# A change to a kernel

A Trainium2 kernel in raw Bass. Each change is traced through the code before it is run; then its result is given, and at the end why.

## The inputs

From the reference program:

~~~python
kernel_name = 'mk_seq_postln_d1_jaxref_r8_8ce2a7'
~~~

The reference program's inputs, by name, type and shape:

~~~text
L0_attn_x: float32 [8, 256, 256]
L0_attn_Wq1: float32 [256, 256]
L0_attn_Wq2: float32 [256, 256]
L0_attn_Wk: float32 [256, 256]
L0_attn_Wv: float32 [256, 256]
L0_attn_Wlam: float32 [256, 16]
L0_attn_Wo: float32 [256, 256]
L0_ffn_router_weight: float32 [8, 256]
L0_ffn_sh_gate: float32 [1024, 256]
L0_ffn_sh_up: float32 [1024, 256]
L0_ffn_sh_down: float32 [256, 1024]
L0_ffn_r_gate: float32 [128, 256]
L0_ffn_r_up: float32 [128, 256]
L0_ffn_r_down: float32 [256, 128]
~~~

## The kernel

This version passes the check below. Parts that the changes do not touch are left out, as marked.

~~~python
from contextlib import ExitStack
import concourse.bass as bass
from concourse import mybir
P = 128
B, T, D = 8, 256, 256
HEADS = 16
HEAD_DIM = D // HEADS
QHEADS = 2 * HEADS
INTER, MOE_INTER, ROUTED = 1024, 128, 8
TT = T // P
DK = D // P
FF_UNITS = (INTER + MOE_INTER) // P
SHARED_UNITS = INTER // P
QK_BLOCKS = 3 * D // P
Q_BLOCKS = 2 * D // P
QK_JOBS = QK_BLOCKS // 2
BLOCK_HEADS = P // HEAD_DIM
PROJ_COLS = 4 * D + HEADS
Q_PARTS = (0, 0, 0, 1, 1, 2)
K_PARTS = (0, 1, 2, 0, 1, 0)
SLOTS = len(Q_PARTS)
K_RUNS = ((5, 1), (3, 2), (0, 3))
STACK_LOADS = SLOTS + len(K_RUNS)
STACK_ROWS = SLOTS * HEAD_DIM
MAX_PARTS = 2
GROUPS = 8
# ... lines 27 to 49 stand in the diff
W_ROUTER = W_OUT + 1
SCALE = float(HEAD_DIM) ** -0.5
NEG = -3.0e38
EPS = 1e-5
RSQRT_SEED = float(0x5F3759DF - 0x400000)
F32 = mybir.dt.float32
F32R = mybir.dt.float32r
BF16 = mybir.dt.bfloat16
I32 = mybir.dt.int32
# ... lines 59 to 61 left out
def build_layer(nc, x, xT, w_proj, w_out, w_gu, w_down, w_router, out):
    with ExitStack() as ctx:
        def sb(name, shape, dt=F32):
            return ctx.enter_context(nc.sbuf_tensor(name, shape, dt))
        def sem(name):
            return ctx.enter_context(nc.semaphore(name))
# ... lines 68 to 76 left out
        xt_raw = sb("xt_raw", [P, DK, T])
        xt_hi, xt_lo = sb("xt_hi", [P, DK, T], F32R), sb("xt_lo", [P, DK, T], F32R)
        parts = sb("parts", [P, 3, QK_BLOCKS, T], BF16)
        rest = sb("rest", [P, QK_JOBS, 2 * T])
# ... lines 81 to 88 left out
        yv = sb("yv", [P, GROUPS, T])
        recip = sb("recip", [P, 3, HEADS])
        y1 = sb("y1", [P, TT, D])
        y2 = sb("y2", [P, TT, D])
        yT_hi, yT_lo = sb("yT_hi", [P, DK, T], F32R), sb("yT_lo", [P, DK, T], F32R)
        x_in = sb("x_in", [P, TT, D])
        z1 = sb("z1", [P, TT, D])
        x1 = sb("x1", [P, TT, D])
        x1T_hi, x1T_lo = sb("x1T_hi", [P, DK, T], F32R), sb("x1T_lo", [P, DK, T], F32R)
# ... lines 98 to 103 stand in the diff
        h_hi, h_lo = sb("h_hi", [P, FF_UNITS, T], F32R), sb("h_lo", [P, FF_UNITS, T], F32R)
        logitT = sb("logitT", [ROUTED, T])
        top8 = sb("top8", [P, TT, 8])
        comb = sb("comb", [P, 6, TT])
        z2 = sb("z2", [P, TT, D])
        out_t = sb("out_t", [P, TT, D])
        prob_flat = prob[:, :, :, :].rearrange("p a b c -> p (a b c)")
        wp_raw = prob_flat[:, 0:DK * PROJ_COLS].rearrange("p (k n) -> p k n", k=DK)
        wo_raw, wr_raw = z1[:, :, :], z2[:, :, 0:P]
        gu_cols = 2 * FF_UNITS * P
        yv_cols = GROUPS * T
        GU_PIECES = ((1, slice(0, gu_cols), prob_flat[:, DK * PROJ_COLS:DK * PROJ_COLS + gu_cols]),
                     (0, slice(0, yv_cols), yv[:, :, :].rearrange("p g t -> p (g t)")),
                     (0, slice(yv_cols, gu_cols), out_t[:, 0, 0:gu_cols - yv_cols]))
# ... lines 118 to 121 left out
        def proj_chunk(c):
            return slice(c * 2 * P, (c + 1) * 2 * P if c < QK_JOBS else PROJ_COLS)
        ring = [ctx.enter_context(nc.psum_tensor(f"ring{k}", [P, 512], F32)) for k in range(RING)]
        ybank = [ctx.enter_context(nc.psum_tensor(f"ybank{k}", [P, 512], F32)) for k in range(2)]
        misc = ctx.enter_context(nc.psum_tensor("misc", [P, 512], F32))
# ... lines 127 to 138 left out
        xt_hi_done, xt_lo_done = sem("xt_hi_done"), sem("xt_lo_done")
        qk_full, qk_h_done, qk_rest_done, qk_m_done, qk_l_done = (sem(n) for n in ("qk_full", "qk_h_done", "qk_rest_done", "qk_m_done", "qk_l_done"))
        v_full, v_copied, v_done = sem("v_full"), sem("v_copied"), sem("v_done")
        s_full, max_done = sem("s_full"), sem("max_done")
        maxT_full, max_h_done, max_l_done = sem("maxT_full"), sem("max_h_done"), sem("max_l_done")
        t_full, exp_done, causal_done, pv_full, yv_done = (sem(n) for n in ("t_full", "exp_done", "causal_done", "pv_full", "yv_done"))
        y1_full, y2_full, y1_done, y2_done, y_done = (sem(n) for n in ("y1_full", "y2_full", "y1_done", "y2_done", "y_done"))
        yT_full, yT_hi_done, yT_lo_done, wo_full, z1_done = (sem(n) for n in ("yT_full", "yT_hi_done", "yT_lo_done", "wo_full", "z1_done"))
        x1_done, x1T_full, x1T_hi_done, x1T_lo_done, residual_done = (sem(n) for n in ("x1_done", "x1T_full", "x1T_hi_done", "x1T_lo_done", "residual_done"))
        attn_step = sem("attn_step")
        gu_full, gate_th_done, gate_done, h_done, h_hi_done, h_lo_done = (sem(n) for n in ("gu_full", "gate_th_done", "gate_done", "h_done", "h_hi_done", "h_lo_done"))
# ... lines 150 to 160 stand in the diff
        @block.sync
        def _(sp):
            def load_xt(b):
                if not is_first(b):
                    sp.wait_ge(xt_hi_done, b)
                    sp.wait_ge(xt_lo_done, b)
                    own_wait(sp)
                sp.dma_start(xt_raw[:, :, :], xT[b].rearrange("(k p) t -> p k t", p=P)).then_inc(xt_loaded, 16)
            def store_part(b, n, p):
                sp.wait_ge((qk_h_done, qk_m_done, qk_l_done)[p], b * QK_JOBS + n + 1)
# ... lines 171 to 176 left out
            def load_stacks(b, p):
                sp.wait_ge(parts_stored[p], (b + 1) * (16 * QK_JOBS))
# ... lines 179 to 185 left out
            def load_max(b):
                for p, made in enumerate((max_h_done, max_l_done)):
                    sp.wait_ge(made, b + 1)
                    sp.dma_start(q_stack[STACK_ROWS + p:STACK_ROWS + p + 1, :, :, :], max_parts[:, p, :]).then_inc(max_loaded, 16)
            def load_x(b):
                if not is_first(b):
# ... lines 192 to 194 left out
            def store_out(b):
                sp.wait_ge(out_done, (b + 1) * TT)
                own_wait(sp)
                sp.dma_start(out[b].rearrange("(t p) d -> p t d", p=P), out_t[:, :, :]).then_inc(out_stored, 16)
            def iteration(i, has_next=True, has_last=True):
                if has_next and not is_first(i):
                    load_xt(i + 1)
                load_x(i)
                if has_next:
                    store_parts(i + 1, range(QK_JOBS - 1))
                load_max(i)
                if has_next:
                    store_parts(i + 1, range(QK_JOBS - 1, QK_JOBS))
                if is_first(i):
                    for n, (units, raw) in enumerate(DOWN_PIECES):
                        sp.dma_start(raw, w_down.rearrange("(n p) d -> p n d", p=P)[:, units, :]).then_inc(wd_loaded[n], 16)
                if has_last:
                    store_out(i - 2)
                if has_next:
# ... lines 214 to 232 left out
            iteration(0, has_last=False)
            iteration(1, has_last=False)
            with sp.Fori(2, B - 1) as i:
                iteration(i)
            iteration(B - 1, has_next=False)
# ... lines 238 to 241 left out
        def _(pool):
            pool.memset(z2[:, :, :], 0.0).then_inc(consts_made, 1)
# ... lines 244 to 247 left out
            pool.memset(ident_b[:, :], 0.0).then_inc(const_step, 1)
            pool.memset(mask_b[:, :], 0.0).then_inc(const_step, 1)
            pool.memset(v_ones[:, :, :, HEAD_DIM:V_COLS], 0.0).then_inc(const_step, 1)
            pool.wait_ge(const_step, 5)
            for m in (ident, ident_b):
                pool.affine_select(out=m[:, :], in_=m[:, :], compare_op=ALU.not_equal, fill=1.0, base=0,
                                   pattern=[[-1, P]], channel_multiplier=1).then_inc(consts_made, 1)
# ... lines 255 to 260 stand in the diff
                for n in jobs:
                    pool.wait_ge(qk_m_done, b * QK_JOBS + n + 1)
                    view = "p (b t) -> p b t"
                    pool.tensor_tensor(parts[:, 2, 2 * n:2 * n + 2, :], rest[:, n, :].rearrange(view, b=2),
                                       parts[:, 1, 2 * n:2 * n + 2, :], ALU.subtract).then_inc(qk_l_done, 1)
            def split_weight(n, lo, raw, hi):
                pool.wait_ge(mlp_w_hi_done, n)
                pool.tensor_tensor(lo, raw, hi.bitcast(F32), ALU.subtract).then_inc(mlp_w_lo_done, 1)
            def h_rests(b, units):
                for n in units:
                    pool.wait_ge(h_hi_done, b * FF_UNITS + n + 1)
                    pool.tensor_tensor(h_lo[:, n, :], h_full[:, n % RING, :], h_hi[:, n, :].bitcast(F32),
                                       ALU.subtract).then_inc(h_lo_done, 1)
            def causal(b, groups):
                for g in groups:
                    first = prob[:, g % RING, 0:2, :].rearrange("p x (h q) -> p (x h) q", h=2)[:, :, 0:P]
                    last = prob[:, g % RING, 2, :].rearrange("p (h q) -> p h q", q=P)
                    for units, v in ((2, first), (3, last)):
                        pool.wait_ge(exp_done, b * T_UNITS + 3 * g + units)
                        own_wait(pool)
                        pool.affine_select(out=v, in_=v, compare_op=ALU.is_ge, fill=0.0, base=0,
                                           pattern=[[0, 4], [1, P]], channel_multiplier=-1).then_inc(causal_done, 1)
            def iteration(i, has_next, has_prev):
                if is_first(i):
# ... lines 285 to 300 stand in the diff
                    for n, (units, raw) in enumerate(DOWN_PIECES):
                        split_weight(W_GATE_UP + n + 1, wd_lo[:, units, :], raw, wd_hi[:, units, :])
            third_parts(0)
            iteration(0, True, False)
            iteration(1, True, True)
            with pool.Fori(2, B - 1) as i:
                iteration(i, True, True)
            iteration(B - 1, False, True)
            h_rests(B - 1, range(FF_UNITS))
        @block.scalar
        def _(act):
            def copy(o, i):
                return nc.scalar.activation(o, i, ACT.Copy)
            def split_xt(b):
                act.wait_ge(xt_loaded, (b + 1) * 16)
                copy(xt_hi[:, :, :], xt_raw[:, :, :]).then_inc(xt_hi_done, 1)
            def first_part(b, n):
                act.wait_ge(qk_full, b * QK_JOBS + n + 1)
                copy(parts[:, 0, 2 * n:2 * n + 2, :], qk_bank(b, n)[:, :].rearrange("p (b t) -> p b t", b=2)).then_inc(qk_h_done, 1)
            def second_part(b, n):
                act.wait_ge(qk_rest_done, b * QK_JOBS + n + 1)
                copy(parts[:, 1, 2 * n:2 * n + 2, :], rest[:, n, :].rearrange("p (b t) -> p b t", b=2)).then_inc(qk_m_done, 1)
            def values(b, t):
                act.wait_ge(v_full, b * TT + t + 1)
                copy(v_ones[:, t, :, 0:HEAD_DIM], ring[1 + t][:, 0:D].rearrange("p (h d) -> p h d", h=HEADS)).then_inc(v_copied, 1)
                act.activation(lam_th[:, t, :], ring[1 + t][:, D:D + HEADS], ACT.Tanh, scale=0.5).then_inc(v_done, 1)
            def max_first(b):
                act.wait_ge(maxT_full, b + 1)
                if not is_first(b):
                    act.wait_ge(max_loaded, b * (16 * MAX_PARTS))
                copy(max_parts[:, 0, :], misc[0:QHEADS, 0:T]).then_inc(max_h_done, 1)
            def exps(b, g, units=range(3)):
                for u in units:
                    act.wait_ge(t_full, b * T_UNITS + 3 * g + u + 1)
                    if u == 0 and g >= RING:
                        act.wait_ge(pv_full, b * GROUPS + g - RING + 1)
                    act.activation(prob[:, g % RING, u, :], ring[u][:, :], ACT.Exp, scale=SCALE).then_inc(exp_done, 1)
            def gate_tanh(b, n):
                act.wait_ge(gu_full, b * FF_UNITS + n + 1)
                if is_first(b) and n == 0:
# ... lines 341 to 343 left out
                act.activation(gate_t[:, n % RING, :], ff[n % 2][:, 0:T], ACT.Tanh, scale=0.5).then_inc(gate_th_done, 1)
# ... lines 345 to 353 left out
                    if n > 0:
                        h_first(b, n - 1)
            def yT_first(b):
                act.wait_ge(yT_full, b + 1)
                copy(yT_hi[:, :, :], misc[:, :].rearrange("p (k t) -> p k t", k=DK)).then_inc(yT_hi_done, 1)
            def residual(b):
                act.wait_ge(x1_done, (b + 1) * TT)
# ... lines 361 to 366 stand in the diff
            def router(b, bank=ff[0]):
                act.wait_ge(logitT_full, b + 1)
                copy(logitT[:, :], bank[0:ROUTED, 0:T]).then_inc(logitT_done, 1)
            def router_exp(b):
                act.wait_ge(router_step, b * ROUTER_STEPS + 1)
                act.activation(comb[:, 1, :], comb[:, 0, :], ACT.Exp).then_inc(top_exp_done, 1)
            def iteration(i, has_next=True, has_prev=True):
                if has_next:
                    split_xt(i + 1)
                    for p in range(2):
                        act.wait_ge(parts_stored[p], (i + 1) * (16 * QK_JOBS))
                for u in range(S_UNITS):
                    if is_first(i) and u == QK_AT[0] + 3:
                        for n, (k, cols, raw) in enumerate(GU_PIECES):
                            split_weight(wg_hi[:, k, cols], raw, wg_loaded[n], mlp_w_hi_done)
# ... lines 382 to 390 stand in the diff
                            router(i - 1)
                        if u == LOGIT_AT + 1:
                            router_exp(i - 1)
                if has_prev and TANH_FIRST:
                    mlp_units(i - 1, FF_LAST_MAX)
                max_first(i)
                if has_prev:
# ... lines 398 to 405 stand in the diff
                if has_prev:
                    h_first(i - 1, FF_MAX[-1])
                exps(i, 1)
# ... lines 409 to 414 stand in the diff
                        split_weight(wd_hi[:, units, :], raw, wd_loaded[n], mlp_w_hi_done)
                if has_prev:
                    residual(i - 1)
                    mlp_units(i - 1, FF_Y0)
                    mlp_units(i - 1, FF_Y1)
                if has_next:
                    values(i + 1, 0)
                yT_first(i)
                if has_prev:
                    mlp_units(i - 1, FF_YT)
                if has_next:
                    values(i + 1, 1)
                if has_prev:
# ... lines 428 to 431 left out
            split_xt(0)
            for c in range(QK_JOBS):
                split_weight(wp_hi[:, :, proj_chunk(c)], wp_raw[:, :, proj_chunk(c)], wp_loaded[c])
                if c > 0:
                    first_part(0, c - 1)
            split_weight(wp_hi[:, :, proj_chunk(QK_JOBS)], wp_raw[:, :, proj_chunk(QK_JOBS)], wp_loaded[QK_JOBS])
            second_part(0, 0)
            first_part(0, QK_JOBS - 1)
            for n in range(1, QK_JOBS):
                second_part(0, n)
            act.wait_ge(consts_made, CONSTS)
            for t in range(TT):
                values(0, t)
            split_weight(wo_hi[:, :, :], wo_raw, wo_loaded)
            split_weight(wr_hi[:, :, :], wr_raw, wr_loaded)
            iteration(0, has_prev=False)
            iteration(1)
# ... lines 449 to 454 stand in the diff
            router_exp(B - 1)
            mlp_units(B - 1, range(1, FF_UNITS))
            residual(B - 1)
            h_first(B - 1, FF_UNITS - 1)
        @block.tensor
        def _(pe):
            def product(o, lhs_hi, lhs_lo, rhs_hi, rhs_lo, first, last):
                pe.matmul(o, lhs_lo, rhs_hi, start=first, stop=False)
                pe.matmul(o, lhs_hi, rhs_lo, start=False, stop=False)
                return pe.matmul(o, lhs_hi, rhs_hi, start=False, stop=last)
            def qk_job(b, n):
                if n == 0:
                    pe.wait_ge(xt_hi_done, b + 1)
                    pe.wait_ge(xt_lo_done, b + 1)
                if is_first(b):
# ... lines 470 to 476 stand in the diff
                    else:
                        pe.wait_ge(z1_done, b - 1)
                for h in range(2):
                    f = slice((2 * n + h) * P, (2 * n + h + 1) * P)
                    for k in range(DK):
                        mm = product(qk_bank(b, n)[:, h * T:(h + 1) * T], wp_hi[:, k, f], wp_lo[:, k, f],
                                     xt_hi[:, k, :], xt_lo[:, k, :], k == 0, k == DK - 1)
                mm.then_inc(qk_full, 1)
            def v_job(b, t):
                q = slice(t * P, (t + 1) * P)
                w = slice(3 * D, PROJ_COLS)
                for k in range(DK):
                    mm = product(ring[1 + t][:, 0:D + HEADS], xt_hi[:, k, q], xt_lo[:, k, q], wp_hi[:, k, w], wp_lo[:, k, w],
# ... lines 490 to 498 left out
            def s_unit(b, u):
                if u == 0:
                    if not is_first(b):
                        pe.wait_ge(exp_done, b * T_UNITS - RING + 1)
                elif u < RING:
# ... lines 504 to 519 left out
            def max_job(b, has_prev):
                pe.wait_ge(max_done, b * S_UNITS + S_UNITS)
                if has_prev:
                    pe.wait_ge(x1T_lo_done, b)
                for t in range(TT):
                    mm = pe.transpose(misc[0:QHEADS, t * P:(t + 1) * P], neg_max[:, t, :], ident[:, :])
# ... lines 526 to 538 left out
                        for j in range(2):
                            n = 2 * g + j
                            mm = pe.matmul(ring[u][:, j * T:(j + 1) * T].rearrange("p (h q) -> p h q", h=2), k_head(rows, n, slice(P, T)),
                                           q_pair(rows, n, slice(P, T)), start=True, stop=True)
                    mm.then_inc(t_full, 1)
            def pv_group(b, g, has_next):
                bank = ybank[g % 2]
# ... lines 546 to 552 stand in the diff
                    pe.wait_ge(y2_done, b * TT)
                for t in range(TT):
                    pe.wait_ge(causal_done, b * (2 * GROUPS) + 2 * g + t + 1)
                    for j in range(4):
                        if t == 0:
                            p = prob[:, g % RING, j // 2, (j % 2) * T:(j % 2 + 1) * T]
                        else:
# ... lines 560 to 562 left out
                mm.then_inc(pv_full, 1)
            def y_jobs(b, t):
                for k, (done, full) in enumerate(((y1_done, y1_full), (y2_done, y2_full))):
                    if t == 0:
                        pe.wait_ge(yv_done, b * GROUPS + (k + 1) * (GROUPS // 2))
                        pe.wait_ge(yv_done, b * GROUPS + GROUPS - 1 + k)
                    else:
                        pe.wait_ge(done, b * TT + t)
# ... lines 571 to 578 stand in the diff
                        mm = pe.transpose(misc[:, k * T + t * P:k * T + (t + 1) * P], y1[:, t, k * P:(k + 1) * P], ident[:, :])
                mm.then_inc(yT_full, 1)
            def wo_job(b):
                pe.wait_ge(yT_hi_done, b + 1)
                pe.wait_ge(yT_lo_done, b + 1)
                pe.wait_ge(y1_done, (b + 1) * TT)
                if is_first(b):
                    pe.wait_ge(w_hi_done, W_OUT)
                    pe.wait_ge(w_lo_done, W_OUT)
                for t in range(TT):
                    q = slice(t * P, (t + 1) * P)
                    for k in range(DK):
                        mm = product(ybank[0][:, t * D:(t + 1) * D], yT_hi[:, k, q], yT_lo[:, k, q], wo_hi[:, k, :], wo_lo[:, k, :],
                                     k == 0, k == DK - 1)
                mm.then_inc(wo_full, 1)
            def x1T_job(b):
                pe.wait_ge(yT_lo_done, b + 1)
                for t in range(TT):
                    pe.wait_ge(x1_done, b * TT + t + 1)
                    for k in range(DK):
                        mm = pe.transpose(misc[:, k * T + t * P:k * T + (t + 1) * P], x1[:, t, k * P:(k + 1) * P], ident[:, :])
                mm.then_inc(x1T_full, 1)
            def gu_units(b, units, router_first=True):
                for n in units:
# ... lines 603 to 615 left out
                    if is_first(b) and n == 0:
# ... lines 617 to 623 left out
            def router_job(b, bank=ff[0]):
                pe.wait_ge(x1T_hi_done, b + 1)
                pe.wait_ge(x1T_lo_done, b + 1)
                if not is_first(b):
# ... lines 628 to 634 left out
            def logit_job(b, bank=ff[1]):
                if not is_first(b):
# ... lines 637 to 642 left out
            def down(bank, t, units, first, last):
                for n in units:
                    q = slice(t * P, (t + 1) * P)
                    mm = product(bank[:, t * D:(t + 1) * D], h_hi[:, n, q], h_lo[:, n, q], wd_hi[:, n, :], wd_lo[:, n, :],
                                 n == first, n == last)
                return mm
            def shared_chunk(b, c, bank=ff[1]):
# ... lines 650 to 653 left out
                elif bank is not ff[1]:
# ... lines 655 to 666 left out
            def iteration(i, has_next=True, has_prev=True, has_last=True):
                pe.wait_ge(stack_loaded, (i + 1) * (16 * STACK_LOADS))
                for u in range(S_UNITS):
                    s_unit(i, u)
                    if has_next and u in QK_AT:
                        qk_job(i + 1, QK_AT.index(u))
                    if has_last and u in SHARED_AT:
                        shared_chunk(i - 2, SHARED_AT.index(u))
                    if has_prev and u == X1T_AT:
                        x1T_job(i - 1)
                    if has_prev and u == ROUTER_AT:
                        router_job(i - 1)
                    if has_last and u == ROUTED_AT:
                        routed_job(i - 2)
                    if has_prev and u == LOGIT_AT:
                        logit_job(i - 1)
                if has_prev:
                    gu_units(i - 1, FF_LAST_MAX)
                max_job(i, has_prev)
                if has_prev:
                    gu_units(i - 1, FF_MAX)
                pe.wait_ge(max_loaded, (i + 1) * (16 * MAX_PARTS))
                for g in range(GROUPS + 2):
                    if g < GROUPS:
# ... lines 691 to 696 stand in the diff
                if has_prev:
                    gu_units(i - 1, FF_Y0)
                y_jobs(i, 1)
                if has_prev:
# ... lines 701 to 707 stand in the diff
                    v_job(i + 1, 1)
                wo_job(i)
            for n in range(QK_JOBS):
                qk_job(0, n)
            pe.wait_ge(w_hi_done, W_PROJ)
            pe.wait_ge(w_lo_done, W_PROJ)
            for t in range(TT):
                v_job(0, t)
            pe.wait_ge(consts_made, CONSTS)
            iteration(0, has_prev=False, has_last=False)
            iteration(1, has_last=False)
# ... lines 719 to 721 left out
            iteration(B - 1, has_next=False)
# ... lines 723 to 727 left out
            router_job(B - 1, ybank[1])
            gu_units(B - 1, range(0, 1), router_first=False)
            logit_job(B - 1, ybank[0])
# ... lines 731 to 735 left out
        def _(dve):
            def stepper(semaphore, done):
                count = [done]
                def step(ins):
                    count[0] = count[0] + 1
                    ins.then_inc(semaphore, 1)
                def settle():
# ... lines 743 to 762 stand in the diff
                for t in range(TT):
# ... lines 764 to 774 stand in the diff
            def qk_rest(b, n):
                dve.wait_ge(qk_h_done, b * QK_JOBS + n + 1)
                dve.tensor_tensor(rest[:, n, :].rearrange("p (b t) -> p b t", b=2), qk_bank(b, n)[:, :].rearrange("p (b t) -> p b t", b=2),
                                  parts[:, 0, 2 * n:2 * n + 2, :], ALU.subtract).then_inc(qk_rest_done, 1)
            def row_max(b, u):
                dve.wait_ge(s_full, b * S_UNITS + u + 1)
                if u < QHEADS // 4:
# ... lines 782 to 787 left out
            def max_second(b):
                dve.wait_ge(max_h_done, b + 1)
                dve.tensor_tensor(max_parts[:, 1, :], misc[0:QHEADS, 0:T], max_parts[:, 0, :], ALU.subtract).then_inc(max_l_done, 1)
            def mlp_unit(b, n):
                dve.wait_ge(gate_th_done, b * FF_UNITS + n + 1)
                dve.scalar_tensor_tensor(gate_t[:, n % RING, :], gate_t[:, n % RING, :], 1.0, ff[n % 2][:, 0:T], ALU.add,
                                         ALU.mult).then_inc(gate_done, 1)
# ... lines 795 to 797 left out
                dve.scalar_tensor_tensor(h_full[:, n % RING, :], gate_t[:, n % RING, :], 0.5, ff[n % 2][:, T:2 * T], ALU.mult,
                                         ALU.mult).then_inc(h_done, 1)
            def evacuate_pv(b, g):
                dve.wait_ge(pv_full, b * GROUPS + g + 1)
                dve.tensor_copy(yv[:, g, :], ybank[g % 2][:, 0:T]).then_inc(yv_done, 1)
            def normalize_y(b, t, step, settle):
# ... lines 804 to 808 left out
                step(dve.reciprocal(recip[:, 0, :], heads(ybank[0])[:, :, HEAD_DIM]))
                dve.wait_ge(y2_full, b * TT + t + 1)
                step(dve.reciprocal(recip[:, 1, :], heads(ybank[1])[:, :, HEAD_DIM]))
                settle()
                step(dve.tensor_tensor(recip[:, 2, :], recip[:, 1, :], lam[:, t, :], ALU.mult))
                view = "p (h d) -> p h d"
                dve.tensor_tensor(y1[:, t, :].rearrange(view, h=HEADS), heads(ybank[0])[:, :, 0:HEAD_DIM], wide(recip[:, 0, :]),
                                  ALU.mult).then_inc(y1_done, 1)
                settle()
                dve.tensor_tensor(y2[:, t, :].rearrange(view, h=HEADS), heads(ybank[1])[:, :, 0:HEAD_DIM], wide(recip[:, 2, :]),
                                  ALU.mult).then_inc(y2_done, 1)
                dve.wait_ge(y1_done, b * TT + t + 1)
                dve.wait_ge(y2_done, b * TT + t + 1)
                dve.tensor_tensor(y1[:, t, :], y1[:, t, :], y2[:, t, :], ALU.subtract).then_inc(y_done, 1)
            def yT_second(b):
                dve.wait_ge(yT_hi_done, b + 1)
                dve.tensor_tensor(yT_lo[:, :, :], misc[:, :].rearrange("p (k t) -> p k t", k=DK), yT_hi[:, :, :].bitcast(F32),
                                  ALU.subtract).then_inc(yT_lo_done, 1)
            def add_input(b):
                dve.wait_ge(wo_full, b + 1)
                dve.wait_ge(x_loaded, (b + 1) * 16)
                dve.tensor_tensor(z1[:, :, :], ybank[0][:, :].rearrange("p (t d) -> p t d", t=TT), x_in[:, :, :], ALU.add).then_inc(z1_done, 1)
                dve.wait_ge(z1_done, b + 1)
            def x1T_second(b):
                dve.wait_ge(x1T_hi_done, b + 1)
                dve.tensor_tensor(x1T_lo[:, :, :], misc[:, :].rearrange("p (k t) -> p k t", k=DK), x1T_hi[:, :, :].bitcast(F32),
                                  ALU.subtract).then_inc(x1T_lo_done, 1)
            def router_top(b, step, bank=ff[1]):
# ... lines 837 to 841 left out
                step(dve.tensor_tensor(comb[:, 0, :], top8[:, :, 1], top8[:, :, 0], ALU.subtract))
            def router_sum(b, step, settle):
                dve.wait_ge(top_exp_done, b + 1)
                step(dve.tensor_scalar(comb[:, 2, :], comb[:, 1, :], 1.0, None, ALU.add))
                settle()
                step(dve.reciprocal(comb[:, 3, :], comb[:, 2, :]))
                settle()
                step(dve.tensor_tensor(comb[:, 4, :], comb[:, 1, :], comb[:, 3, :], ALU.mult))
                settle()
                step(dve.tensor_tensor(comb[:, 5, :], comb[:, 3, :], comb[:, 4, :], ALU.add))
            def add_shared(b, bank=ff[1]):
                dve.wait_ge(shared_full, b + 1)
                dve.wait_ge(residual_done, b + 1)
                dve.tensor_tensor(z2[:, :, :], bank[:, :].rearrange("p (t d) -> p t d", t=TT), z2[:, :, :], ALU.add).then_inc(z2_shared_done, 1)
            def add_routed(b, bank=ff[0]):
                dve.wait_ge(routed_full, b + 1)
                dve.wait_ge(z2_shared_done, b + 1)
                dve.wait_ge(router_step, (b + 1) * ROUTER_STEPS)
                for t in range(TT):
# ... lines 861 to 870 stand in the diff
                norm2 = stepper(norm2_step, (i - 2) * LN_STEPS)
# ... lines 872 to 889 stand in the diff
                        if u - 1 == SHARED_AT[-1]:
                            add_shared(i - 2)
                        if u - 1 == ROUTED_AT:
# ... lines 893 to 901 stand in the diff
                max_second(i)
                attn[0](dve.tensor_scalar(lam[:, :, :], lam_th[:, :, :], 0.5, 0.5, ALU.mult, ALU.add))
                if has_prev:
                    if not H_FIRST:
# ... lines 906 to 916 stand in the diff
                        dve.wait_ge(mlp_w_lo_done, W_GATE_UP)
# ... lines 918 to 924 stand in the diff
                            second_norm_end(i - 2, *norm2)
                normalize_y(i, 0, *attn)
                if has_prev:
                    for n in FF_Y0:
                        mlp_unit(i - 1, n)
                normalize_y(i, 1, *attn)
                if has_prev:
# ... lines 932 to 934 left out
                if has_prev:
# ... lines 936 to 938 left out
                norm_stats(0, z1, *attn)
            def split_weight(n, lo, raw, hi):
                dve.wait_ge(w_hi_done, n)
                dve.tensor_tensor(lo, raw, hi.bitcast(F32), ALU.subtract).then_inc(w_lo_done, 1)
            dve.sem_inc(z2_done, TT)
            split_xt(0)
            for c in range(QK_JOBS):
                split_weight(c + 1, wp_lo[:, :, proj_chunk(c)], wp_raw[:, :, proj_chunk(c)], wp_hi[:, :, proj_chunk(c)])
                if c > 0:
                    qk_rest(0, c - 1)
            split_weight(W_PROJ, wp_lo[:, :, proj_chunk(QK_JOBS)], wp_raw[:, :, proj_chunk(QK_JOBS)], wp_hi[:, :, proj_chunk(QK_JOBS)])
            qk_rest(0, QK_JOBS - 1)
            split_weight(W_OUT, wo_lo[:, :, :], wo_raw, wo_hi[:, :, :])
            split_weight(W_ROUTER, wr_lo[:, :, :], wr_raw, wr_hi[:, :, :])
            iteration(0, has_prev=False, has_last=False)
            iteration(1, has_last=False)
# ... lines 955 to 965 stand in the diff
            last_router = stepper(router_step, (B - 1) * ROUTER_STEPS)
            router_top(B - 1, last_router[0], ybank[0])
            norm2 = stepper(norm2_step, (B - 2) * LN_STEPS)
            for n in range(FF_UNITS):
                mlp_unit(B - 1, n)
# ... lines 971 to 977 stand in the diff
                    second_norm_end(B - 2, *norm2)
# ... lines 979 to 985 stand in the diff
_OUT = ((B, T, D), "float32")
def kernel(**inputs):
    import numpy as np
    import concourse.bacc as bacc
    from concourse.bass_utils import run_bass_kernel_spmd
    a = {n[len("L0_"):]: np.asarray(v) for n, v in inputs.items()}
    gate = np.concatenate([a["ffn_sh_gate"], a["ffn_r_gate"]]).reshape(FF_UNITS, 1, P, D)
# ... lines 993 to 1008 left out
~~~

## The check

Each version is built for the chip and then run in the instruction-level simulator with its race detector on. The run must end, and the outputs must be finite and agree with the reference within bounds. A version can fail by a data race, a semaphore race, a deadlock, NaN or inf, wrong values, a read of memory that it has not written, or a refusal by the build. The simulator fills memory that was never written with NaN and refuses most reads of bytes that still belong to an earlier tile.

## Change 1, to the kernel above

~~~diff
--- before.py
+++ after.py
@@ -27,23 +27,23 @@
 CONSTS = 5
 ROUTER_STEPS = 5
 NEWTON = 3
-NORM_STATS_STEPS = 2 * TT + 3
-LN_STEPS = NORM_STATS_STEPS + (TT + 1) * NEWTON
+LN_STEPS = 2 * TT + 3 + (TT + 1) * NEWTON
+NORM1_STEPS = LN_STEPS + 1
 V_COLS = 32
 RING = 3
 S_UNITS = QHEADS // 4 + QHEADS // 2
 T_UNITS = 3 * GROUPS
 DOWN_CHUNKS = 4
-QK_AT = (8, 13, 20)
+QK_AT = (8, 14)
+QK_LAST_GROUP = 1
 SHARED_AT = (1, 3, 5, 7)
 X1T_AT = 11
 ROUTER_AT, LOGIT_AT = 16, 19
 ROUTED_AT = 18
 FF_LAST_MAX, FF_MAX, FF_SCORES, FF_Y0, FF_Y1, FF_YT = range(0, 1), range(1, 5), range(5, 6), range(6, 7), range(7, 8), range(8, 9)
-SPLIT_AT = 5
 TANH_FIRST = True
 H_FIRST = True
-QK_REST_AT = 2
+APPLY_AT = 7
 PROJ_CHUNKS = QK_JOBS + 1
 W_PROJ = PROJ_CHUNKS
 W_OUT = W_PROJ + 1
@@ -98,6 +98,7 @@
         ln_stats = sb("ln_stats", [P, 2, TT, 6])
         ln_mv = sb("ln_mv", [P, 2, TT, 2])
         ln_t = sb("ln_t", [P, 2, 3, TT])
+        ln_shift = sb("ln_shift", [P, TT])
         ln_i = sb("ln_i", [P, 2, TT], I32)
         gate_t = sb("gate_t", [P, RING, T])
         h_full = sb("h_full", [P, RING, T])
@@ -150,11 +151,11 @@
         logitT_full, logitT_done, logit_full, top_done, top_exp_done = (sem(n) for n in ("logitT_full", "logitT_done", "logit_full", "top_done", "top_exp_done"))
         shared_full, routed_full, z2_shared_done, z2_done, out_done = (sem(n) for n in ("shared_full", "routed_full", "z2_shared_done", "z2_done", "out_done"))
         router_step, norm2_step = sem("router_step"), sem("norm2_step")
-        ATTN_STEPS = 1 + 3 * TT + LN_STEPS
+        ATTN_STEPS = 1 + 3 * TT + NORM1_STEPS
         def is_first(b):
             return isinstance(b, int) and b == 0
         def qk_bank(b, n):
-            return misc if is_first(b) and n == QK_JOBS - 1 else ybank[(n + 1) % 2]
+            return (ybank[1], ybank[0], misc)[n]
         def own_wait(eng):
             eng.sem_inc(wait_passed, 1)
         block = ctx.enter_context(nc.Block())
@@ -255,6 +256,9 @@
             pool.affine_select(out=mask_b[:, :], in_=mask_b[:, :], compare_op=ALU.is_ge, fill=NEG, base=0,
                                pattern=[[-1, P]], channel_multiplier=1).then_inc(consts_made, 1)
             pool.memset(v_ones[:, :, :, HEAD_DIM:HEAD_DIM + 1], 1.0).then_inc(consts_made, 1)
+            def split_xt(b):
+                pool.wait_ge(xt_hi_done, b + 1)
+                pool.tensor_tensor(xt_lo[:, :, :], xt_raw[:, :, :], xt_hi[:, :, :].bitcast(F32), ALU.subtract).then_inc(xt_lo_done, 1)
             def third_parts(b, jobs=range(QK_JOBS)):
                 if not is_first(b):
                     pool.wait_ge(parts_stored[2], b * (16 * QK_JOBS))
@@ -285,16 +289,18 @@
                     for n, (k, cols, raw) in enumerate(GU_PIECES):
                         split_weight(n + 1, wg_lo[:, k, cols], raw, wg_hi[:, k, cols])
                 if has_next:
+                    split_xt(i + 1)
                     third_parts(i + 1, range(QK_JOBS - 1))
                 last = FF_MAX[-1]
                 if has_prev:
                     h_rests(i - 1, range(last))
+                causal(i, range(0, 1))
+                if has_prev:
+                    h_rests(i - 1, range(last, last + 1))
+                causal(i, range(1, QK_LAST_GROUP + 2))
                 if has_next:
                     third_parts(i + 1, range(QK_JOBS - 1, QK_JOBS))
-                causal(i, range(0, 1))
-                if has_prev:
-                    h_rests(i - 1, range(last, last + 1))
-                causal(i, range(1, GROUPS))
+                causal(i, range(QK_LAST_GROUP + 2, GROUPS))
                 if has_prev:
                     h_rests(i - 1, range(last + 1, FF_UNITS))
                 if is_first(i):
@@ -361,6 +367,13 @@
                 if not is_first(b):
                     act.wait_ge(out_done, b * TT)
                 copy(z2[:, :, :], x1[:, :, :]).then_inc(residual_done, 1)
+            def first_norm(b):
+                act.wait_ge(attn_step, (b + 1) * ATTN_STEPS)
+                if not is_first(b):
+                    act.wait_ge(residual_done, b)
+                for t in range(TT):
+                    act.activation(x1[:, t, :], z1[:, t, :], ACT.Identity, bias=ln_shift[:, t:t + 1],
+                                   scale=ln_t[:, 0, 1, t:t + 1]).then_inc(x1_done, 1)
             def x1T_first(b):
                 act.wait_ge(x1T_full, b + 1)
                 copy(x1T_hi[:, :, :], misc[:, :].rearrange("p (k t) -> p k t", k=DK)).then_inc(x1T_hi_done, 1)
@@ -382,9 +395,11 @@
                     if has_next:
                         if u in QK_AT:
                             first_part(i + 1, QK_AT.index(u))
-                        if u - 2 in QK_AT[:-1]:
+                        if u - 2 in QK_AT:
                             second_part(i + 1, QK_AT.index(u - 2))
                     if has_prev:
+                        if u == APPLY_AT:
+                            first_norm(i - 1)
                         if u == X1T_AT:
                             x1T_first(i - 1)
                         if u == ROUTER_AT:
@@ -398,8 +413,6 @@
                     if not TANH_FIRST:
                         mlp_units(i - 1, FF_LAST_MAX)
                     mlp_units(i - 1, FF_MAX)
-                if has_next:
-                    second_part(i + 1, QK_JOBS - 1)
                 if is_first(i):
                     act.wait_ge(mlp_w_lo_done, 1)
                 exps(i, 0)
@@ -409,6 +422,10 @@
                 if has_prev:
                     gate_tanhs(i - 1, FF_SCORES)
                 for g in range(2, GROUPS):
+                    if has_next and g == QK_LAST_GROUP + 1:
+                        first_part(i + 1, QK_JOBS - 1)
+                    if has_next and g == QK_LAST_GROUP + 2:
+                        second_part(i + 1, QK_JOBS - 1)
                     exps(i, g)
                 if is_first(i):
                     for n, (units, raw) in enumerate(DOWN_PIECES):
@@ -449,6 +466,7 @@
             with act.Fori(2, B - 1) as i:
                 iteration(i)
             iteration(B - 1, has_next=False)
+            first_norm(B - 1)
             x1T_first(B - 1)
             router(B - 1, ybank[1])
             mlp_units(B - 1, range(1))
@@ -470,7 +488,7 @@
                     pe.wait_ge(w_hi_done, n + 1)
                     pe.wait_ge(w_lo_done, n + 1)
                 elif n == QK_JOBS - 1:
-                    pe.wait_ge(qk_rest_done, b * QK_JOBS + 1)
+                    pe.wait_ge(max_l_done, b)
                 elif not isinstance(b, int) or b > 1:
                     if n == 0:
                         pe.wait_ge(y2_done, (b - 1) * TT)
@@ -546,7 +564,7 @@
                 if g >= 2:
                     pe.wait_ge(yv_done, b * GROUPS + g - 1)
                 elif has_next:
-                    pe.wait_ge(qk_rest_done, (b + 2) * QK_JOBS - g)
+                    pe.wait_ge(qk_rest_done, (b + 1) * QK_JOBS + 2 - g)
                 elif g == 0:
                     pe.wait_ge(z1_done, b)
                 else:
@@ -571,8 +589,11 @@
                     for j in range(4):
                         mm = pe.transpose(ybank[k][:, j * P:(j + 1) * P], yv[:, 4 * k + j, t * P:(t + 1) * P], ident[:, :])
                     mm.then_inc(full, 1)
-            def yT_job(b):
-                pe.wait_ge(max_l_done, b + 1)
+            def yT_job(b, has_next):
+                if has_next:
+                    pe.wait_ge(qk_rest_done, (b + 2) * QK_JOBS)
+                else:
+                    pe.wait_ge(max_l_done, b + 1)
                 for t in range(TT):
                     pe.wait_ge(y_done, b * TT + t + 1)
                     for k in range(DK):
@@ -691,6 +712,8 @@
                         t_group(i, g)
                     if g == 0 and has_prev:
                         gu_units(i - 1, FF_SCORES)
+                    if g == QK_LAST_GROUP and has_next:
+                        qk_job(i + 1, QK_JOBS - 1)
                     if g >= 2:
                         pv_group(i, g - 2, has_next)
                 y_jobs(i, 0)
@@ -701,7 +724,7 @@
                     gu_units(i - 1, FF_Y1)
                 if has_next:
                     v_job(i + 1, 0)
-                yT_job(i)
+                yT_job(i, has_next)
                 if has_prev:
                     gu_units(i - 1, FF_YT)
                 if has_next:
@@ -743,20 +766,22 @@
                     dve.wait_ge(semaphore, count[0])
                 return step, settle
             def norm_stats(which, z, step, settle):
-                stats, mv = ln_stats[:, which], ln_mv[:, which]
-                half_var, r, seed = ln_t[:, which, 0, :], ln_t[:, which, 1, :], ln_i[:, which, :]
-                for t in range(TT):
-                    step(dve.bn_stats(stats[:, t, :], z[:, t, :]))
+                for t in range(TT):
+                    step(dve.bn_stats(ln_stats[:, which, t, :], z[:, t, :]))
+            def norm_mean(which, step, settle):
                 settle()
                 own_wait(dve)
                 for t in range(TT):
-                    step(dve.bn_aggr(mv[:, t, :], stats[:, t, :]))
-                settle()
-                step(dve.tensor_scalar(half_var, mv[:, :, 1], EPS, 0.5, ALU.add, ALU.mult))
-                settle()
-                step(dve.tensor_scalar(seed, half_var.bitcast(I32), 1, None, ALU.logical_shift_right))
-                settle()
-                step(dve.tensor_scalar(r.bitcast(I32), seed, -1.0, RSQRT_SEED, ALU.mult, ALU.add))
+                    step(dve.bn_aggr(ln_mv[:, which, t, :], ln_stats[:, which, t, :]))
+            def norm_half(which, step, settle):
+                settle()
+                step(dve.tensor_scalar(ln_t[:, which, 0, :], ln_mv[:, which, :, 1], EPS, 0.5, ALU.add, ALU.mult))
+            def norm_seed(which, step, settle):
+                seed = ln_i[:, which, :]
+                settle()
+                step(dve.tensor_scalar(seed, ln_t[:, which, 0, :].bitcast(I32), 1, None, ALU.logical_shift_right))
+                settle()
+                step(dve.tensor_scalar(ln_t[:, which, 1, :].bitcast(I32), seed, -1.0, RSQRT_SEED, ALU.mult, ALU.add))
             def norm_newton(which, step, settle):
                 half_var, r, a = ln_t[:, which, 0, :], ln_t[:, which, 1, :], ln_t[:, which, 2, :]
                 settle()
@@ -764,11 +789,18 @@
                     step(dve.scalar_tensor_tensor(a[:, t:t + 1], r[:, t:t + 1], r[:, t:t + 1], half_var[:, t:t + 1], ALU.mult, ALU.mult))
                 settle()
                 step(dve.scalar_tensor_tensor(r, a, 1.5, r, ALU.subtract, ALU.mult, reverse0=True))
-            def norm_apply(which, z, y, y_sem, step, settle):
-                settle()
-                for t in range(TT):
-                    dve.tensor_scalar(y[:, t, :], z[:, t, :], ln_mv[:, which, t, 0:1], ln_t[:, which, 1, t:t + 1], ALU.subtract,
-                                      ALU.mult).then_inc(y_sem, 1)
+            def first_norm_step(n, step, settle):
+                if n == 0:
+                    norm_mean(0, step, settle)
+                elif n == 1:
+                    norm_half(0, step, settle)
+                elif n == 2:
+                    norm_seed(0, step, settle)
+                elif n < NEWTON + 3:
+                    norm_newton(0, step, settle)
+                else:
+                    settle()
+                    step(dve.scalar_tensor_tensor(ln_shift[:, :], ln_mv[:, 0, :, 0], -1.0, ln_t[:, 0, 1, :], ALU.mult, ALU.mult))
             def split_xt(b):
                 dve.wait_ge(xt_hi_done, b + 1)
                 dve.tensor_tensor(xt_lo[:, :, :], xt_raw[:, :, :], xt_hi[:, :, :].bitcast(F32), ALU.subtract).then_inc(xt_lo_done, 1)
@@ -861,10 +893,18 @@
                     dve.scalar_tensor_tensor(z2[:, t, :], bank[:, t * D:(t + 1) * D], comb[:, 5, t:t + 1], z2[:, t, :], ALU.mult,
                                              ALU.add).then_inc(z2_done, 1)
                 dve.wait_ge(z2_done, (b + 2) * TT)
+            def second_norm_start(step, settle):
+                norm_stats(1, z2, step, settle)
+                norm_mean(1, step, settle)
+                norm_half(1, step, settle)
+                norm_seed(1, step, settle)
             def second_norm_end(b, step, settle):
                 if not is_first(b):
                     dve.wait_ge(out_stored, (b + 1) * 16)
-                norm_apply(1, z2, out_t, out_done, step, settle)
+                settle()
+                for t in range(TT):
+                    dve.tensor_scalar(out_t[:, t, :], z2[:, t, :], ln_mv[:, 1, t, 0:1], ln_t[:, 1, 1, t:t + 1], ALU.subtract,
+                                      ALU.mult).then_inc(out_done, 1)
             def iteration(i, has_next=True, has_prev=True, has_last=True):
                 attn = stepper(attn_step, i * ATTN_STEPS)
                 router_steps = stepper(router_step, (i - 1) * ROUTER_STEPS)
@@ -872,18 +912,12 @@
                 if has_next:
                     dve.wait_ge(qk_l_done, (i + 1) * QK_JOBS)
                 if has_prev:
-                    before = stepper(attn_step, i * ATTN_STEPS - LN_STEPS + NORM_STATS_STEPS)
+                    before = stepper(attn_step, i * ATTN_STEPS - NORM1_STEPS + TT)
                 for u in range(S_UNITS):
                     row_max(i, u)
-                    if has_next and u == SPLIT_AT:
-                        split_xt(i + 1)
                     if has_prev:
-                        if u < NEWTON:
-                            norm_newton(0, *before)
-                        if u == NEWTON:
-                            if has_last:
-                                dve.wait_ge(residual_done, i - 1)
-                            norm_apply(0, z1, x1, x1_done, *before)
+                        if u < NEWTON + 4:
+                            first_norm_step(u, *before)
                         if u - 2 == X1T_AT:
                             x1T_second(i - 1)
                     if has_last:
@@ -893,9 +927,7 @@
                             add_routed(i - 2)
                     if has_prev and u - 1 == LOGIT_AT:
                         router_top(i - 1, router_steps[0])
-                    if has_prev and u - 3 == LOGIT_AT:
-                        router_sum(i - 1, *router_steps)
-                    if has_next and u - 1 in QK_AT[:-1]:
+                    if has_next and u - 1 in QK_AT:
                         qk_rest(i + 1, QK_AT.index(u - 1))
                 if has_prev and H_FIRST:
                     mlp_unit(i - 1, 0)
@@ -906,11 +938,11 @@
                         mlp_unit(i - 1, 0)
                     for n in FF_MAX:
                         mlp_unit(i - 1, n)
-                        if has_next and n == QK_REST_AT:
-                            qk_rest(i + 1, QK_JOBS - 1)
+                        if n == FF_MAX[0]:
+                            router_sum(i - 1, *router_steps)
                     for n in FF_SCORES:
                         mlp_unit(i - 1, n)
-                elif has_next:
+                if has_next:
                     qk_rest(i + 1, QK_JOBS - 1)
                 for g in range(GROUPS):
                     if g == 0 and is_first(i):
@@ -918,7 +950,7 @@
                     evacuate_pv(i, g)
                     if has_last:
                         if g == 0:
-                            norm_stats(1, z2, *norm2)
+                            second_norm_start(*norm2)
                         elif g <= NEWTON:
                             norm_newton(1, *norm2)
                         elif g == NEWTON + 1:
@@ -955,11 +987,9 @@
             with dve.Fori(2, B - 1) as i:
                 iteration(i)
             iteration(B - 1, has_next=False)
-            first = stepper(attn_step, B * ATTN_STEPS - LN_STEPS + NORM_STATS_STEPS)
-            for _ in range(NEWTON):
-                norm_newton(0, *first)
-            dve.wait_ge(residual_done, B - 1)
-            norm_apply(0, z1, x1, x1_done, *first)
+            first = stepper(attn_step, B * ATTN_STEPS - NORM1_STEPS + TT)
+            for n in range(NEWTON + 4):
+                first_norm_step(n, *first)
             x1T_second(B - 1)
             add_shared(B - 2)
             add_routed(B - 2, ring[1])
@@ -971,7 +1001,7 @@
                 if n == 0:
                     router_sum(B - 1, *last_router)
                 if n == 1:
-                    norm_stats(1, z2, *norm2)
+                    second_norm_start(*norm2)
                 if 1 < n < NEWTON + 2:
                     norm_newton(1, *norm2)
                 if n == NEWTON + 2:
@@ -979,7 +1009,7 @@
             add_shared(B - 1, ring[0])
             add_routed(B - 1, ring[2])
             norm2 = stepper(norm2_step, (B - 1) * LN_STEPS)
-            norm_stats(1, z2, *norm2)
+            second_norm_start(*norm2)
             for _ in range(NEWTON):
                 norm_newton(1, *norm2)
             second_norm_end(B - 1, *norm2)
~~~

### Trace

1. Diff in order.
- Constants: LN_STEPS, new NORM1_STEPS, QK_AT = (8, 14), QK_LAST_GROUP = 1, APPLY_AT = 7; SPLIT_AT and QK_REST_AT go.
- New SBUF `ln_shift` [P, TT]; ATTN_STEPS uses NORM1_STEPS.
- `qk_bank`: job 2 always in `misc`, job 0 in ybank[1], job 1 in ybank[0].
- Pool: new `split_xt` (writes `xt_lo`, increments `xt_lo_done`), called ahead of `third_parts`; the third job's parts move behind causal group 2.
- ACT: new `first_norm` (writes `x1`, increments `x1_done`); `first_part`/`second_part` for job 2 move into the exps loop.
- PE: bank waits in `qk_job`, `pv_group` and `yT_job`; job 2 issued at g == 1.
- DVE: norm helpers split up, `split_xt(i + 1)` removed from the u loop, `first_norm_step` added, `router_sum` and the last `qk_rest` moved; tails adjusted.

2. Step counts. One Newton pass is TT + 1 = 3 steps. LN_STEPS = 4 + 3 + 9 = 16, which matches second norm: stats 2, mean 2, half 1, seed 2, Newton 9. First norm adds the shift, giving 17. ATTN_STEPS = 1 + 6 + 17 = 24. Within iteration i−1, `attn` counts 1 + 6 + 2 = 9, and `before` starts at i*24 − 17 + 2 = i*24 − 15, which is 9 past (i−1)*24. The seven calls u = 0..6 are mean, half, seed, three Newton and shift, 15 steps. The counts agree.

3. `first_norm(b)` on ACT. It waits `attn_step, (b + 1) * ATTN_STEPS`. Could the next `attn_step` increment, the `lam` step of iteration b+1, meet that wait in place of the shift? `lam` follows `max_second`, which waits `max_h_done`; ACT raises that in `max_first`, issued after `first_norm` has passed its wait. The increment is therefore ordered behind the wait.

4. Operands and values of that activation. `ln_shift` is (−mean)·r, written at u = 6, and the output is r·z − mean·r, the old formula rearranged. Scale and bias are [P, 1] fp32 slices, and the Trainium skill's ScalarE page gives out = func(scale·in + bias) with per-partition pointer operands. `x1` is reused: `residual_done, b` covers the previous residual read, and ACT already waited `x1T_full` of the previous batch. `z1` is next written by `add_input`, behind `wo_full`, which lies behind `yT_hi_done` from ACT and behind PE's own `x1_done` waits. `ln_t` and `ln_shift` are rewritten one iteration later, after `x1T_second` waited `x1T_hi_done`. Nothing open there.

5. `xt_lo` moved to Pool: is the overwrite ordered after PE's last reads? Pool waits `xt_hi_done, b + 1`. ACT issues that copy after `values(b - 1, 1)`, which waited `v_full`. PE's `v_job` is the last reader of the previous batch, and matmuls complete in program order, so the bytes are free.

6. Does `xt_lo_done` now take increments from two engines in a racing way? The first comes from DVE's `split_xt(0)`, the later ones from Pool. Pool's increment for batch 1 needs `xt_hi_done` at 2, from ACT's `split_xt(1)`, which is issued after `values(0, t)`. Those wait `v_full`, and PE reached `v_job(0, t)` after its wait for `xt_lo_done` at 1. No mixing of increments.

7. Iteration 0, where Pool's new instruction sits behind other Pool work. Pool's program is:
`if is_first(i): for n, (k, cols, raw) in enumerate(GU_PIECES): split_weight(n + 1, ...)`
and only then `if has_next: split_xt(i + 1)`.
Pool's `split_weight` opens with `pool.wait_ge(mlp_w_hi_done, n)`. With i = 0 the first wait is for 1. So `xt_lo_done` reaches 2 only after `mlp_w_hi_done` has reached all three piece values.

8. Who raises `mlp_w_hi_done`? ACT, in iteration 0's unit loop: `if is_first(i) and u == QK_AT[0] + 3`, that is u = 11, calling `split_weight(wg_hi[:, k, cols], raw, wg_loaded[n], mlp_w_hi_done)`. The only other printed user is the DOWN_PIECES split after the exps loop, later still. The calls ahead of `iteration(0)` pass no such semaphore. ACT's `split_weight` body is left out, but its calls show which semaphore is passed.

9. What does ACT do before u = 11 in iteration 0? At u = 8, `if u in QK_AT: first_part(i + 1, QK_AT.index(u))` runs `first_part(1, 0)`, and at u = 10 `second_part(1, 0)`. `first_part(1, 0)` waits `qk_full, b * QK_JOBS + n + 1` = 1*3 + 0 + 1 = 4. The prologue's three jobs bring `qk_full` to 3; the fourth increment is `qk_job(1, 0)`.

10. PE's `qk_job(1, 0)`, issued at u = 8 of iteration 0, begins with `if n == 0: pe.wait_ge(xt_hi_done, b + 1)` and `pe.wait_ge(xt_lo_done, b + 1)`, both for 2. `xt_hi_done` reaches 2 from ACT's `split_xt(1)` at the iteration's start. `xt_lo_done` stands at 1 from DVE. DVE's former `if has_next and u == SPLIT_AT: split_xt(i + 1)` is deleted, so the second increment can come only from Pool.

11. The chain closes: PE `qk_job(1, 0)` waits on Pool's `split_xt(1)`; Pool stands in front of it waiting `mlp_w_hi_done` ≥ 1; ACT raises that at u = 11; ACT stands at u = 8 waiting `qk_full` ≥ 4; that comes from PE `qk_job(1, 0)`. Is there any other escape, such as a different queue for one of these? Each instruction lies in the one instruction stream of its engine block, and a wait there blocks what follows. With QK_AT[0] = 8 unchanged, the old code avoided the ring because DVE supplied `xt_lo` at u = 5 without passing through Pool.

12. Could the run fail earlier by something else? Up to this point only the prologue and the first s-units of iteration 0 execute. `qk_bank` in the prologue gives ybank[1], ybank[0], misc for jobs 0, 1, 2, the same as the old mapping for batch 0. `first_norm` and `first_norm_step` need `has_prev`, false in iteration 0, so neither has run. `ln_shift` adds 8 bytes per partition.

13. Remaining places, briefly. `pv_group` for g = 0, 1 waits (b+1)*3 + 2 and + 1, the `qk_rest` of jobs 1 and 0, matching the banks. `yT_job` waits (b+2)*3, job 2's rest, before reusing `misc`, and `qk_job(b, 2)` waits `max_l_done, b` before writing it. Job 2 is issued after `t_group` 1; ACT takes it at g = 2, DVE ahead of `evacuate_pv(i, 0)`. These match, but lie beyond the stopping point.

14. Weighing: the only fault found is the ring in iteration 0 between Pool, ACT and PE. It depends on program order and counts alone, so it arises on every schedule, before any moved norm code runs. The forecast is a run that stops with PE, ACT and Pool waiting on each other.

Verdict before the run: it deadlocks (chance of passing: 3 in 100).

### Result

The version deadlocked.

~~~text
DeadlockException: Deadlock detected!
simulate(): machine quiescent with 64 timeline(s) still parked — deadlock:
  core 0 I-103: parked on SemWait { wait: SyncWait { sync_type: semaphore, id: 129, ant_name: Some("qk_h_done"), wait_mode: sem_ge_imm, wait_value: Some(4), wait_reg: None }, receive_overhead_ns: 0 }
  core 0 I-1501: parked on SemWait { wait: SyncWait { sync_type: semaphore, id: 127, ant_name: Some("xt_lo_done"), wait_mode: sem_ge_imm, wait_value: Some(2), wait_reg: None }, receive_overhead_ns: 29 }
~~~

## Trying a fix

Steps 7 to 11 found this ring. I-1501, parked on `xt_lo_done` at 2, fits PE's `qk_job(1, 0)`; I-103, on `qk_h_done` at 4, fits SP's `store_part(1, 0, 0)`, which needs ACT's `first_part(1, 0)`. Pool must issue `split_xt(1)` before its GU_PIECES waits.

~~~diff
--- before.py
+++ after.py
@@ -286,9 +286,10 @@
                                            pattern=[[0, 4], [1, P]], channel_multiplier=-1).then_inc(causal_done, 1)
             def iteration(i, has_next, has_prev):
+                if has_next:
+                    split_xt(i + 1)
                 if is_first(i):
                     for n, (k, cols, raw) in enumerate(GU_PIECES):
                         split_weight(n + 1, wg_lo[:, k, cols], raw, wg_hi[:, k, cols])
                 if has_next:
-                    split_xt(i + 1)
                     third_parts(i + 1, range(QK_JOBS - 1))
                 last = FF_MAX[-1]
~~~

In iteration 0 Pool then waits only for `xt_hi_done` at 2, which ACT raises before its units, so `xt_lo_done` reaches 2 without `mlp_w_hi_done`. PE fills the bank, ACT reaches u = 11 and the weight splits follow. Later iterations keep their Pool order, and no count or space changes. The risk is a fault in the moved norm or the third job's bank that the stop hid; their recounted waits and step totals agree, so a pass is likely. Chance of passing: 88 in 100.

The patched version passed the check.

The pass confirms that the new Pool order ends the stop, and that the simulator met no second fault behind it; the patched version was not run on a chip. The patch cures the fault and keeps `split_xt` on Pool. In `iteration(0)` Pool's `GU_PIECES` splits now stand behind that subtract. Moving ACT's `GU_PIECES` splits ahead of `first_part(1, 0)` should open the ring too, provided that the loads behind `wg_loaded`, whose lines are left out, do not wait for that part; no run tested that.

## Why change 1 failed

The rule that decides the case comes from the code, and the Trainium skill's architecture page agrees: each engine runs its own instruction stream and meets the others only through semaphores, so a moved instruction inherits every wait in front of it. Before the change DVE made `xt_lo` at `SPLIT_AT` = 5, with no printed wait for `mlp_w_hi_done` ahead of it in its stream; its weight splits in the prologue waited only for `w_hi_done`, which ACT raises before `iteration(0)`. DVE did wait for Pool there, so the words "without passing through Pool" in step 11 are too wide: `dve.wait_ge(qk_l_done, (i + 1) * QK_JOBS)` stood ahead of the unit loop, but `third_parts(0)` raises that count before Pool's weight splits. A chip would hang too (not run).

The trace in hindsight. The forecast was right, by the real cause. Steps 7 to 11 decided it, and the ring that they trace holds. Step 8 read the semaphore from the printed calls because ACT's `split_weight` body is left out; the parked wait on `xt_lo_done` and the passing reorder bear that reading out. The pass of the patched version shows that no second fault was met behind the ring in the simulator, which agrees with steps 2 to 6 and 13.

To carry over. When an instruction moves to another engine, list every wait ahead of it in that engine's stream, the first-iteration branches included, and follow each to its producer to see whether that producer needs the moved result.
